# A change to a kernel

A Trainium2 kernel in raw Bass for eight cores. Each change is traced through the code before it is run; then its result is given, and at the end why.

## The inputs

From the reference program:

~~~python
kernel_name = 'mk_recurrent_d1_jaxref_r8_1d55e1'
_drawn_inputs = setup_inputs
def setup_inputs(seed: int=0):
    np.random.seed(seed)
    _w = jnp.asarray
    def _L0_attn_setup():
        import jax, jax.numpy as jnp
        import numpy as np
        B, L, D, H = (2, 256, 128, 16)
        Dh = D // H
        key = jax.random.key(seed)
        kx, kq, kk, kv, ko = jax.random.split(key, 5)
        scale = 1.0 / np.sqrt(D)
        return {'x': jax.random.normal(kx, (B, L, D), dtype=jnp.float32), 'Wq': jax.random.normal(kq, (D, H, Dh), dtype=jnp.float32) * scale, 'Wk': jax.random.normal(kk, (D, H, Dh), dtype=jnp.float32) * scale, 'Wv': jax.random.normal(kv, (D, H, Dh), dtype=jnp.float32) * scale, 'Wout': jax.random.normal(ko, (H, Dh, D), dtype=jnp.float32) * (1.0 / np.sqrt(D))}
    _L0_attn_in = _L0_attn_setup()
    def _L0_ffn_setup():
        import jax, jax.numpy as jnp
        import numpy as np
        DIM = 128
        HIDDEN = 384
        SCALE = 1.0 / 127.0
        def _dequant(w_int, dtype):
            return w_int.astype(dtype) * jnp.asarray(SCALE, dtype)
        key = jax.random.key(seed)
        k_x, k_g, k_u, k_d = jax.random.split(key, 4)
        x = jax.random.normal(k_x, (4, 256, DIM), dtype=jnp.float32)
        w_gate = jax.random.randint(k_g, (HIDDEN, DIM), -127, 128, dtype=jnp.int32)
        w_up = jax.random.randint(k_u, (HIDDEN, DIM), -127, 128, dtype=jnp.int32)
        w_down = jax.random.randint(k_d, (DIM, HIDDEN), -127, 128, dtype=jnp.int32)
        return {'x': x, 'w_gate': w_gate, 'w_up': w_up, 'w_down': w_down}
    _L0_ffn_in = _L0_ffn_setup()
    _d = {'L0_attn_x': _L0_attn_in['x'], 'L0_attn_Wq': _L0_attn_in['Wq'], 'L0_attn_Wk': _L0_attn_in['Wk'], 'L0_attn_Wv': _L0_attn_in['Wv'], 'L0_attn_Wout': _L0_attn_in['Wout'], 'L0_ffn_w_gate': _L0_ffn_in['w_gate'], 'L0_ffn_w_up': _L0_ffn_in['w_up'], 'L0_ffn_w_down': _L0_ffn_in['w_down']}
    _x0 = _d['L0_attn_x']
    _d['L0_attn_x'] = jax.random.normal(jax.random.fold_in(jax.random.key(seed), 1), (16, 512, 128), dtype=_x0.dtype)
    del _x0
    return _d
def setup_inputs(seed=0):
    import zlib
    import numpy as np
    out = dict(_drawn_inputs(seed))
    spreads = {}
    factors = {}
    for name, (base, spread) in spreads.items():
        noise = np.random.default_rng([zlib.crc32(name.encode()), seed]).standard_normal(out[name].shape)
        drawn = base * np.exp(spread * noise) if base else spread * noise
        out[name] = jnp.asarray(drawn.astype(out[name].dtype))
    for name, factor in factors.items():
        out[name] = (out[name] * factor).astype(out[name].dtype)
    return out
~~~

## The kernel

This version passes the check below. Parts that the changes do not touch are left out, as marked.

~~~python
from contextlib import ExitStack
import concourse.bass as bass
from concourse import mybir
F32 = mybir.dt.float32
BF16 = mybir.dt.bfloat16
I32 = mybir.dt.int32
ACT = mybir.ActivationFunctionType
ALU = mybir.AluOpType
AXIS_X = mybir.AxisListType.X
CORES = 8
BATCHES, L, D, H = 16, 512, 128, 16
NB = BATCHES // CORES
E = D // H
HID = 384
T = L // 128
HC = HID // 128
SL = H // 2
QUARTERS = 4
N_Q = NB * QUARTERS
PAIRS = [(0, 0), (0, 1), (1, 0), (1, 1), (0, 2), (2, 0)]
MAX_ROW, MAX_STEP = 6, 32
G = 64
GROUPS = L // G
MASKED = -3.0e38
TWO_ONES = 1.0019378662109375
SCALE = 1.0 / 127.0
EPS = 1e-5
NEWTON = 3
WARM_UP = 8
TILES = [([7], slice(7, 8)), ([6, 0], slice(6, 8)), ([5, 1], slice(5, 8, 2)), ([4, 2], slice(4, 8, 3)), ([3], slice(3, 4))]
N_T = len(TILES)
PASS2 = [[(0, 0, 0)], [(1, 0, 0)], [(0, 1, 0), (0, 3, 384)], [(1, 1, 0), (1, 3, 384)], [(0, 2, 0), (1, 2, 256)]]
UNITS = 2 * len(PASS2)
MASKS = 7
MASKS_FOR = (2, 6, 7, 6)
STEPS = 10
BEHIND = 8
ATTEND_AT = {7: (0, 0, L), 11: (1, 128, L), 13: (3, 384, L), 14: (2, 256, L)}
ATTEND_LAST = {9: (0, 0, L), 11: (1, 128, L), 13: (3, 384, L), 14: (2, 256, L)}
def start1(n):
    return STEPS * n
def start2(n):
    return start1(n + 1) + BEHIND
LAST = start2(N_Q - 1) + 24
NORMS = [(half, 0, T) for half in range(2 * NB - 1)] + [(2 * NB - 1, 0, T // 2), (2 * NB - 1, T // 2, T)]
OUTS = [(b, 0, T) for b in range(NB - 1)] + [(NB - 1, 0, T // 2), (NB - 1, T // 2, T)]
O_EV_AT = {start2(2 * half + 1) + (14 if t1 == T else 11): p for p, (half, t0, t1) in enumerate(NORMS)}
BEFORE = [(("xT", 0), "m"), (("qk", 0, 0), "a0"), (("qk", 0, 1), "a1"), (("gate", 0, 0), "s0"), (("up", 0, 0), "s1"),
          (("gate", 0, 1), "o"), (("xT", 1), "m"), (("qk", 1, 0), "b0"), (("qk", 1, 1), "b1"), (("up", 0, 1), "m")]
FILL = [(("gate", 0, 2), "s0"), (("up", 0, 2), "s1"), (("v", 0), "o"), (("v", 1), "m"),
        (("gate", 1, 0), "s0"), (("up", 1, 0), "s1"), (("gate", 1, 1), "o"), (("up", 1, 1), "m"),
        (("gate", 1, 2), "s0"), (("up", 1, 2), "s1"), (("down", 0), "o")]
def make_jobs():
    at = {}
    for step, job in enumerate(FILL):
        at.setdefault(step, []).append(job)
    for n in range(N_Q):
        at.setdefault(start1(n + 1) + 1, []).append((("max", n), "m"))
    at.setdefault(start1(2) + 5, []).append((("down", 1), "m"))
    for p, (half, t0, t1) in enumerate(NORMS):
        k = start2(2 * half + 1)
        if t1 - t0 == T:
            at.setdefault(k + 16, []).append((("o_nat", p), "m"))
        else:
            at.setdefault(k + 16 if t0 else k + 12, []).append((("o_nat", p), "a0" if t0 else "m"))
    for q, (b, t0, t1) in enumerate(OUTS):
        k = start2(QUARTERS * (b + 1) - 1)
        if t1 - t0 == T:
            at.setdefault(k + 18, []).append((("oT", q), "m"))
            at.setdefault(k + 20, []).append((("out", q), "m"))
        else:
            at.setdefault(k + 18 if t0 else k + 15, []).append((("oT", q), "a0" if t0 else "m"))
            at.setdefault(k + 19 if t0 else k + 17, []).append((("out", q), "a0" if t0 else "m"))
    return at
JOBS = make_jobs()
ORDER = BEFORE + [job for step in sorted(JOBS) for job in JOBS[step]]
BANK = dict(ORDER)
TURNS = {bank: [name for name, b in ORDER if b == bank] for bank in ("m", "a0", "a1", "b0", "b1", "s0", "s1", "o")}
FIRST = {name for name, _ in BEFORE + FILL}
def build(nc, x, wq, wk, wv, wout, wg, wu, wd, out):
    ctx = ExitStack()
    with ctx:
        def sb(name, shape, dt=F32):
            return ctx.enter_context(nc.sbuf_tensor(name, shape, dt))
        def pb(name, banks=1):
            return ctx.enter_context(nc.psum_tensor(name, [128, banks, 512], F32))
        def sem(name):
            return ctx.enter_context(nc.semaphore(name))
# ... lines 89 to 93 left out
        ident, ident_b = sb("ident", [128, 128]), sb("ident_b", [128, 128], BF16)
        diag_f, diag = sb("diag_f", [128, G]), sb("diag", [128, 2, G], BF16)
        spare = sb("spare", [128, 2])
        x_nat = [sb(f"x_nat{b}", [128, T, D]) for b in range(NB)]
        x_hat = [sb(f"x_hat{b}", [128, T, D]) for b in range(NB)]
        xT = [sb(f"xT{b}", [128, L]) for b in range(NB)]
# ... lines 100 to 102 left out
        parts = [sb(f"parts{b}", [128, 2, 3, L], BF16) for b in range(NB)]
        rest = [sb(f"rest{b}", [128, 2, L]) for b in range(NB)]
        stack = [sb(f"stack{b}", [128, 2 * SL, L], BF16) for b in range(NB)]
# ... lines 106 to 109 left out
        probs = [sb(f"probs{n}", [128, UNITS, L]) for n in range(2)]
        o_ev = [sb(f"o_ev{n}", [128, L]) for n in range(2)]
        rden = [sb(f"rden{n}", [128, T, 8]) for n in range(2)]
        o_norm = [sb(f"o_norm{b}", [128, T, 2, 8, E]) for b in range(NB)]
        oT = [sb(f"oT{b}", [128, L]) for b in range(NB)]
# ... lines 115 to 117 left out
        g_out = [sb(f"g_out{b}", [128, L]) for b in range(NB)]
        y_sb = [sb(f"y_sb{b}", [128, L]) for b in range(NB)]
        s1 = [pb(f"s1_{n}", 2) for n in range(2)]
        s2 = [pb(f"s2_{n}") for n in range(2)]
        ov_bank, m_bank = pb("ov"), pb("mb")
        ov = ov_bank[:, 0, :]
        bank = {"a0": s1[0][:, 0, :], "a1": s1[0][:, 1, :], "b0": s1[1][:, 0, :], "b1": s1[1][:, 1, :],
                "s0": s2[0][:, 0, :], "s1": s2[1][:, 0, :], "o": ov, "m": m_bank[:, 0, :]}
        x_in, x1_in, w_qk, w_gu, w_v, w_d, w_o = (sem(n) for n in ("x_in", "x1_in", "w_qk", "w_gu", "w_v", "w_d", "w_o"))
        ident_set, ident_ready, identb_ready, diag_ready = (sem(n) for n in ("ident_set", "ident_ready", "identb_ready", "diag_ready"))
        q_set, k_set = [sem(f"q_set{b}") for b in range(NB)], [sem(f"k_set{b}") for b in range(NB)]
# ... lines 129 to 131 left out
        xhat = [sem(f"xhat{b}_ready") for b in range(NB)]
        xT_out = sem("xT_out")
        hi_out, mid_out, r1_done, lo_done = (sem(n) for n in ("hi_out", "mid_out", "r1_done", "lo_done"))
        stack_in = [sem(f"stack_in{b}") for b in range(NB)]
        s1_full, s1_red = sem("s1_full"), sem("s1_red")
        nm_ready, mT_out, m_in = sem("nm_ready"), sem("mT_out"), [sem(f"m_in{n}") for n in range(2)]
        s2_full, exp_done, masked, pv_done, ov_out = (sem(n) for n in ("s2_full", "exp_done", "masked", "pv_done", "ov_out"))
        silu_done, up_out, h_done, tf_done, g_done = (sem(n) for n in ("silu_done", "up_out", "h_done", "tf_done", "g_done"))
        rden_done, on_ready, oT_out, sg_done, y_done, stored = (
            sem(n) for n in ("rden_done", "on_ready", "oT_out", "sg_done", "y_done", "stored"))
        full = {n: sem(f"{n}_full") for n in ("xT", "qk", "v", "gate", "up", "down", "max", "o_nat", "oT", "out")}
        def number(name):
            kind, b, c = (*name, 0)[:3]
            return {"qk": 2 * b + c, "gate": HC * b + c, "up": HC * b + c}.get(kind, b) + 1
        def await_full(eng, name):
            eng.wait_ge(full[name[0]], number(name))
            return bank[BANK[name]]
        def read_out(name):
            return {"xT": xT_out, "qk": r1_done, "v": v_out, "gate": silu_done, "up": up_out, "down": g_done,
                    "max": mT_out, "o_nat": on_ready, "oT": oT_out, "out": sg_done}[name[0]], number(name)
        def tokens(t, b):
            return t[b].rearrange("(t p) d -> p t d", p=128)
        def step_of_pass2(k):
            n, i = divmod(k - start2(0), STEPS)
            return (n, i) if 0 <= n < N_Q and i < UNITS else None
        pitch, parts_pitch = 2 * SL * L, 6 * L
        def spread(eng, b, pair):
            i, j = PAIRS[pair]
            src = bass.AP(parts[b], i * L, [[parts_pitch, 128], [(3 + j - i) * L, 2], [1, L]])
            dst = bass.AP(stack[b], pair * pitch, [[8 * pitch, 16], [L, 2 * SL], [1, L]])
            eng.dma_start(dst, src).then_inc(stack_in[b], 16)
        def blocks_of(b, u):
            return stack[b][:, u::2, :].bitcast(F32)
        block = ctx.enter_context(nc.Block())
        @block.sync
        def _(sp):
            sp.dma_start(x_nat[0][:, :, :], tokens(x, 0)).then_inc(x_in, 16)
            sp.dma_start(wqk_sb[0][:, :], wq[:, :]).then_inc(w_qk, 16)
            sp.dma_start(wqk_sb[1][:, :], wk[:, :]).then_inc(w_qk, 16)
            sp.dma_start(x_nat[1][:, :, :], tokens(x, 1)).then_inc(x1_in, 16)
            for b in range(NB):
                sp.wait_ge(q_set[b], 1)
                sp.wait_ge(k_set[b], 1)
                for pairs, ready in (((0,), hi_out), ((1, 2, 3), mid_out), ((4, 5), lo_done)):
                    sp.wait_ge(ready, 2 * b + 2)
                    for pair in pairs:
                        spread(sp, b, pair)
            def send_max(n):
                b, g = divmod(n, QUARTERS)
                sp.wait_ge(mT_out, n + 1)
                for d in range(2):
                    dst = bass.AP(stack[b], MAX_ROW * pitch + 2 * (2 * g + d) * L, [[MAX_STEP * pitch, 4], [G, GROUPS], [1, G]])
                    src = bass.AP(mT_sb, (n % 2) * 128 + d * G, [[256, 4 * GROUPS], [1, G]])
                    sp.dma_start(dst, src).then_inc(m_in[n % 2], 16)
            def store(q):
                b, t0, t1 = OUTS[q]
                sp.wait_ge(y_done, q + 1)
                sp.dma_start(tokens(out, b)[:, t0:t1, :],
                             y_sb[b][:, :].rearrange("p (t d) -> p t d", t=T)[:, t0:t1, :]).then_inc(stored, 16)
            for n in range(N_Q):
                send_max(n)
                if n == 6:
                    store(0)
            for q in range(1, len(OUTS)):
                store(q)
            sp.wait_ge(stored, 16 * len(OUTS))
        @block.gpsimd
        def _(pool):
# ... lines 200 to 226 left out
            def hidden(b, c):
                n = HC * b + c + 1
                pool.wait_ge(silu_done, n)
                pool.wait_ge(up_out, n)
                nc.gpsimd.tensor_tensor(hT[b][:, c, :], hT[b][:, c, :], gate_s[b][:, c, :], ALU.mult).then_inc(h_done, 1)
            def mask(n, r):
                pool.wait_ge(exp_done, UNITS * n + 2 * r + 2)
                pair = probs[n % 2][:, 2 * r:2 * r + 2, :].rearrange("p u (n c) -> p u n c", c=128)
                if r < 2:
                    blocks = [pair[:, :, 0, :]]
                elif r < 4:
                    blocks = [pair[:, 0, 0::3, :], pair[:, 1, 0::3, :]]
                else:
                    blocks = [pair[:, :, :, :].rearrange("p u n c -> p (u n) c")[:, 0::2, :]]
                for part in blocks:
                    nc.gpsimd.affine_select(out=part, in_=part, compare_op=ALU.is_ge, fill=0.0, base=0,
                                            pattern=[[0, part.shape[1]], [1, 128]],
                                            channel_multiplier=-1).then_inc(masked, 1)
# ... lines 245 to 248 left out
            for b in range(NB):
                for c in range(HC):
                    hidden(b, c)
            for k in range(LAST):
                at = step_of_pass2(k)
                if at and at[1] % 2:
                    mask(at[0], at[1] // 2)
        @block.scalar
        def _(act):
            def copy(dst, src):
                return nc.scalar.activation(dst, src, ACT.Copy)
            act.dma_start(wg_int[:, :], wg[:, :]).then_inc(w_gu, 16)
            act.dma_start(wu_int[:, :], wu[:, :]).then_inc(w_gu, 16)
            act.dma_start(wv_sb[:, :], wv[:, :]).then_inc(w_v, 16)
            act.dma_start(wd_int[:, :, :], wd.rearrange("(c p) d -> p c d", p=128)).then_inc(w_d, 16)
# ... lines 264 to 266 left out
            def high(b, u):
                copy(parts[b][:, u, 0, :], await_full(act, ("qk", b, u))).then_inc(hi_out, 1)
            def middle(b, u):
                act.wait_ge(r1_done, 2 * b + u + 1)
                copy(parts[b][:, u, 1, :], rest[b][:, u, :]).then_inc(mid_out, 1)
# ... lines 272 to 293 left out
            def exponent(n, i):
                m = UNITS * n + i
                if i == 0 and n >= 2:
                    act.wait_ge(pv_done, T * (n - 1))
                act.wait_ge(s2_full, m + 1)
                nc.scalar.activation(probs[n % 2][:, i, :], s2[m % 2][:, 0, :], ACT.Exp,
                                     scale=float(E) ** -0.5).then_inc(exp_done, 1)
            read(("xT", 0))
            act.wait_ge(w_gu, 32)
            nc.scalar.activation(wg_f[:, :], wg_int[:, :], ACT.Copy, scale=SCALE)
            nc.scalar.activation(wu_f[:, :], wu_int[:, :], ACT.Copy, scale=SCALE).then_inc(gu_scaled, 1)
            high(0, 0)
            high(0, 1)
            middle(0, 0)
            middle(0, 1)
            read(("xT", 1))
            read(("gate", 0, 0))
            read(("up", 0, 0))
            high(1, 0)
            high(1, 1)
            read(("gate", 0, 1))
            middle(1, 0)
            middle(1, 1)
            read(("up", 0, 1))
            act.wait_ge(w_d, 16)
            nc.scalar.activation(wd_f[:, :, :], wd_int[:, :, :], ACT.Copy, scale=SCALE).then_inc(wd_scaled, 1)
            act.wait_ge(w_o, 16)
            nc.scalar.activation(wo_sb[:, :], wo_nat[:, :], ACT.Copy, scale=0.5).then_inc(wo_scaled, 1)
            for k in range(LAST):
                at = step_of_pass2(k)
                if at:
                    exponent(*at)
                for name, _ in JOBS.get(k, []):
                    read(name)
                if k in O_EV_AT:
                    p = O_EV_AT[k]
                    half, t0, t1 = NORMS[p]
                    act.wait_ge(pv_done, 2 * T * half + T + t1)
                    if half >= 2:
                        act.wait_ge(full["o_nat"], half - 1)
                    copy(o_ev[half % 2][:, 128 * t0:128 * t1], ov[:, 128 * t0:128 * t1]).then_inc(ov_out, 1)
        @block.vector
        def _(dve):
            nc.vector.memset(blocks_of(0, 0), 0.0).then_inc(q_set[0], 1)
# ... lines 338 to 343 left out
            def normalise(b):
                for t in range(T):
                    last = nc.vector.bn_stats(stats[b][:, t, :], x_nat[b][:, t, :])
                chained(last)
                for t in range(T):
                    last = nc.vector.bn_aggr(moments[b][:, t, :], stats[b][:, t, :])
                chained(last)
                v, y, w = var_e[b], rstd[b], newt[b]
                chained(nc.vector.tensor_scalar(v[:, :], moments[b][:, :, 1], EPS, None, ALU.add))
                chained(nc.vector.tensor_scalar(y[:, :].bitcast(I32), v[:, :].bitcast(I32),
                                                -0.5, float(0x5F3759DF), ALU.mult, ALU.add))
                for _ in range(NEWTON):
                    chained(nc.vector.tensor_tensor(w[:, :], y[:, :], y[:, :], ALU.mult))
                    chained(nc.vector.scalar_tensor_tensor(w[:, :], w[:, :], -0.5, v[:, :], ALU.mult, ALU.mult))
                    chained(nc.vector.scalar_tensor_tensor(y[:, :], w[:, :], 1.5, y[:, :], ALU.add, ALU.mult))
                for t in range(T):
                    nc.vector.tensor_scalar(x_hat[b][:, t, :], x_nat[b][:, t, :], moments[b][:, t, 0:1], y[:, t:t + 1],
                                            ALU.subtract, ALU.mult).then_inc(xhat[b], 1)
            dve.wait_ge(x_in, 16)
            normalise(0)
            dve.wait_ge(x1_in, 16)
            normalise(1)
            def reduce_tile(n, t):
                m = N_T * n + t
                dve.wait_ge(s1_full, m + 1)
                if t == 0 and n >= 2:
                    dve.wait_ge(nm_ready, 2 * (n - 1))
                col = 0
                for group in TILES[t][0]:
                    width = G * (group + 1)
                    last = nc.vector.tensor_reduce(rowmax[:, n % 2, :, group], s1[m % 2][:, :, col:col + width],
                                                   AXIS_X, ALU.max)
                    col += width
                last.then_inc(s1_red, 1)
            def split_max(n):
                dve.wait_ge(s1_red, N_T * (n + 1))
                if n >= 2:
                    dve.wait_ge(full["max"], n - 1)
                nc.vector.tensor_scalar(negmax[:, n % 2, :, 0, :], rowmax[:, n % 2], -1.0, None, ALU.mult).then_inc(nm_ready, 1)
                dve.wait_ge(nm_ready, 2 * n + 1)
                nc.vector.scalar_tensor_tensor(negmax[:, n % 2, :, 1, :], rowmax[:, n % 2], -1.0, negmax[:, n % 2, :, 0, :],
                                               ALU.mult, ALU.subtract).then_inc(nm_ready, 1)
            def split_r1(b, u):
                src = await_full(dve, ("qk", b, u))
                dve.wait_ge(hi_out, 2 * b + u + 1)
                nc.vector.tensor_tensor(rest[b][:, u, :], src, parts[b][:, u, 0, :], ALU.subtract).then_inc(r1_done, 1)
            def split_lo(b, u):
                dve.wait_ge(mid_out, 2 * b + u + 1)
                nc.vector.tensor_tensor(parts[b][:, u, 2, :], rest[b][:, u, :], parts[b][:, u, 1, :],
                                        ALU.subtract).then_inc(lo_done, 1)
            def read(name):
                kind = name[0]
                if kind == "max":
                    n = name[1]
                    src = await_full(dve, name)
                    if n >= 2:
# ... lines 400 to 403 left out
                    dve.wait_ge(tf_done, name[1] + 1)
                    nc.vector.scalar_tensor_tensor(g_out[name[1]][:, :], tanh_f[:, :], 1.0, src,
                                                   ALU.add, ALU.mult).then_inc(g_done, 1)
                elif kind == "o_nat":
                    p = name[1]
                    half, t0, t1 = NORMS[p]
                    b, f = divmod(half, 2)
# ... lines 411 to 428 left out
                for split in (split_r1, split_lo):
                    for u in range(2):
                        split(b, u)
            for k in range(LAST):
                n, i = divmod(k, STEPS)
                if i == 0 and 1 <= n <= N_Q:
                    split_max(n - 1)
                if n < N_Q and i % 2 == 0:
                    reduce_tile(n, i // 2)
                for name, _ in JOBS.get(k - 1, []) if k else []:
                    read(name)
        @block.tensor
        def _(pe):
            mm = nc.tensor.matmul
            def transposes(name, dst, tile, t0=0, t1=T, ready=None):
                for t in range(t0, t1):
                    if ready is not None:
                        pe.wait_ge(ready, t + 1)
                    last = nc.tensor.transpose(dst[:, 128 * t:128 * t + 128], tile(t), ident[:, :])
                last.then_inc(full[name[0]], 1)
            def make(name):
                kind, b = name[0], name[1]
                where = BANK[name]
                dst = bank[where]
                turn = TURNS[where].index(name)
                if turn and (TURNS[where][turn - 1] not in FIRST or name in FIRST or where == "m"):
                    pe.wait_ge(*read_out(TURNS[where][turn - 1]))
                elif turn:
                    pe.wait_ge(s1_red, N_T * N_Q)
                if kind == "xT":
                    pe.wait_ge(ident_ready, 1)
                    transposes(name, dst, lambda t: x_hat[b][:, t, :], ready=xhat[b])
# ... lines 461 to 481 left out
                            last = mm(dst[:, 128 * t:128 * t + 128], hT[b][:, c, 128 * t:128 * t + 128], wd_f[:, c, :],
                                      start=c == 0, stop=c == HC - 1)
                    last.then_inc(full[kind], 1)
                elif kind == "max":
                    n = name[1]
                    pe.wait_ge(identb_ready, 1)
                    pe.wait_ge(nm_ready, 2 * n + 2)
                    mm(dst[0:32, 0:128], negmax[:, n % 2].rearrange("p s a g -> p (s a g)"), ident_b[:, :],
                       start=True, stop=True).then_inc(full[kind], 1)
                elif kind == "o_nat":
                    half, t0, t1 = NORMS[name[1]]
                    pe.wait_ge(ov_out, name[1] + 1)
                    transposes(name, dst, lambda t: o_ev[half % 2][:, 128 * t:128 * t + 128], t0, t1)
# ... lines 495 to 506 left out
            def pass1(n, t):
                b, g = divmod(n, QUARTERS)
                m = N_T * n + t
                if n == 0 and t == 0:
                    pe.wait_ge(identb_ready, 1)
                    pe.wait_ge(diag_ready, 2)
                    pe.wait_ge(r1_done, 2)
                if n == 0 and t == 1:
                    pe.wait_ge(r1_done, 4)
                if g == 0 and t == 0:
                    pe.wait_ge(stack_in[b], 16 * len(PAIRS))
                if m >= 2:
                    pe.wait_ge(s1_red, m - 1)
                groups, chunks = TILES[t]
                col = 0
                for group in groups:
# ... lines 523 to 538 left out
            def pass2(n, i):
                r, side = divmod(i, 2)
                b, g = divmod(n, QUARTERS)
                m = UNITS * n + i
                if m < 2:
                    pe.wait_ge(*read_out(TURNS[("s0", "s1")[m]][-1]))
                if i == 0:
                    pe.wait_ge(m_in[n % 2], 32 * (n // 2 + 1))
                if m >= 2:
                    pe.wait_ge(exp_done, m - 1)
                rows = slice(G * side, G * side + G)
                for d, j, col in PASS2[r]:
                    slot = 2 * g + d
                    for h in range(2):
                        last = mm(s2[m % 2][G * h:G * h + G, 0, col:col + L - 128 * j],
                                  stack[b][rows, 2 * slot + 1, 128 * j + G * h:128 * j + G * h + G],
                                  stack[b][rows, 2 * slot, 128 * j:L], start=True, stop=True)
                last.then_inc(s2_full, 1)
            def attend(n, j, q0, q1):
                b, g = divmod(n, QUARTERS)
                f, sub = divmod(g, 2)
                if j == 0 and g == 0:
                    pe.wait_ge(v_out, b + 1)
                if j == 0 and n == 0:
                    pe.wait_ge(*read_out(TURNS["o"][-1]))
                if j == 0 and sub == 0 and n:
                    pe.wait_ge(ov_out, n // 2)
                pe.wait_ge(masked, MASKS * n + MASKS_FOR[j])
                for c in range(4):
                    d, side = divmod(c, 2)
                    r, col = {0: (d, 0), 1: (2 + d, 0), 2: (4, 256 * d), 3: (2 + d, 384)}[j]
                    col += q0 - 128 * j
                    last = mm(ov[32 * c:32 * c + 32, q0:q1], v_cols[b][:, j, f, sub, c, :],
                              probs[n % 2][:, 2 * r + side, col:col + q1 - q0],
                              start=sub == 0 and j == 0, stop=sub == 1 and j == 2, skip_group_check=True)
                if q1 == L:
                    last.then_inc(pv_done, 1)
            pe.wait_ge(ident_ready, 1)
            for _ in range(WARM_UP):
                mm(ov[:, 0:128], ident[:, :], ident[:, :], start=True, stop=True)
            for name, _ in BEFORE:
                make(name)
            for k in range(LAST):
                n, i = divmod(k, STEPS)
                if n < N_Q and i % 2 == 0:
                    pass1(n, i // 2)
                at = step_of_pass2(k)
                if at:
                    pass2(*at)
                for n in range(N_Q):
                    attend_at = ATTEND_LAST if n == N_Q - 1 else ATTEND_AT
                    if k - start2(n) in attend_at:
                        attend(n, *attend_at[k - start2(n)])
                for name, _ in JOBS.get(k, []):
                    make(name)
_INS = ["L0_attn_x", "L0_attn_Wq", "L0_attn_Wk", "L0_attn_Wv", "L0_attn_Wout",
        "L0_ffn_w_gate", "L0_ffn_w_up", "L0_ffn_w_down"]
def kernel(**inputs):
    import concourse.bacc as _bacc
    import numpy as _np
    from concourse import mybir as _mybir
    from concourse.bass_utils import run_bass_kernel_spmd as _run
    def by_slot(w):
        return w.reshape(D, 2, 2, 2, 2, E).transpose(0, 3, 5, 1, 4, 2).reshape(D, D)
    a = {name: _np.asarray(inputs[name]) for name in _INS}
    laid = {
        "wq": by_slot(a["L0_attn_Wq"]), "wk": by_slot(a["L0_attn_Wk"]), "wv": a["L0_attn_Wv"].reshape(D, D),
# ... lines 606 to 612 left out
    args = [nc.dram_tensor(f"in_{name}", maps[0][f"in_{name}"].shape, _mybir.dt.from_np(maps[0][f"in_{name}"].dtype),
                           kind="ExternalInput").ap() for name in ("x", *laid)]
    args.append(nc.dram_tensor("y", (NB, L, D), _mybir.dt.float32, kind="ExternalOutput").ap())
# ... lines 616 to 619 left out
~~~

## The check

Each version is built for the chip and then run in the instruction-level simulator with its race detector on. The run must end, and the outputs must be finite and agree with the reference within bounds. A version can fail by a data race, a semaphore race, a deadlock, NaN or inf, wrong values, a read of memory that it has not written, or a refusal by the build. The simulator fills memory that was never written with NaN and refuses most reads of bytes that still belong to an earlier tile.

## Change 1, to the kernel above

~~~diff
--- before.py
+++ after.py
@@ -26,57 +26,61 @@
 SCALE = 1.0 / 127.0
 EPS = 1e-5
 NEWTON = 3
-WARM_UP = 8
+WARM_UP = 18
+RING = 3
 TILES = [([7], slice(7, 8)), ([6, 0], slice(6, 8)), ([5, 1], slice(5, 8, 2)), ([4, 2], slice(4, 8, 3)), ([3], slice(3, 4))]
 N_T = len(TILES)
 PASS2 = [[(0, 0, 0)], [(1, 0, 0)], [(0, 1, 0), (0, 3, 384)], [(1, 1, 0), (1, 3, 384)], [(0, 2, 0), (1, 2, 256)]]
 UNITS = 2 * len(PASS2)
 MASKS = 7
 MASKS_FOR = (2, 6, 7, 6)
-STEPS = 10
-BEHIND = 8
-ATTEND_AT = {7: (0, 0, L), 11: (1, 128, L), 13: (3, 384, L), 14: (2, 256, L)}
-ATTEND_LAST = {9: (0, 0, L), 11: (1, 128, L), 13: (3, 384, L), 14: (2, 256, L)}
-def start1(n):
-    return STEPS * n
-def start2(n):
-    return start1(n + 1) + BEHIND
-LAST = start2(N_Q - 1) + 24
+ATTENDS = [(0, 0, L), (1, 128, L), (3, 384, L), (2, 256, L)]
+N_A = len(ATTENDS)
 NORMS = [(half, 0, T) for half in range(2 * NB - 1)] + [(2 * NB - 1, 0, T // 2), (2 * NB - 1, T // 2, T)]
 OUTS = [(b, 0, T) for b in range(NB - 1)] + [(NB - 1, 0, T // 2), (NB - 1, T // 2, T)]
-O_EV_AT = {start2(2 * half + 1) + (14 if t1 == T else 11): p for p, (half, t0, t1) in enumerate(NORMS)}
-BEFORE = [(("xT", 0), "m"), (("qk", 0, 0), "a0"), (("qk", 0, 1), "a1"), (("gate", 0, 0), "s0"), (("up", 0, 0), "s1"),
-          (("gate", 0, 1), "o"), (("xT", 1), "m"), (("qk", 1, 0), "b0"), (("qk", 1, 1), "b1"), (("up", 0, 1), "m")]
-FILL = [(("gate", 0, 2), "s0"), (("up", 0, 2), "s1"), (("v", 0), "o"), (("v", 1), "m"),
-        (("gate", 1, 0), "s0"), (("up", 1, 0), "s1"), (("gate", 1, 1), "o"), (("up", 1, 1), "m"),
-        (("gate", 1, 2), "s0"), (("up", 1, 2), "s1"), (("down", 0), "o")]
-def make_jobs():
-    at = {}
-    for step, job in enumerate(FILL):
-        at.setdefault(step, []).append(job)
-    for n in range(N_Q):
-        at.setdefault(start1(n + 1) + 1, []).append((("max", n), "m"))
-    at.setdefault(start1(2) + 5, []).append((("down", 1), "m"))
-    for p, (half, t0, t1) in enumerate(NORMS):
-        k = start2(2 * half + 1)
-        if t1 - t0 == T:
-            at.setdefault(k + 16, []).append((("o_nat", p), "m"))
+HEAD = """xT0 q0@a0 k0@a1 gate0.0 up0.0 gate0.1@o xT1 q1@b0 k1@b1 up0.1 gate0.2 up0.2@o"""
+BODY = """
+row v0 gate1.0 row up1.0@o gate1.1 row up1.1 row gate1.2 up1.2@o row v1
+row mx row down0 row row down1 row key key
+row key key mx row key key row key key at row key key row key key at
+row key key at mx row key at key ev row key key on at row key key row key key at
+row key key at mx row key at key row key key at row key key row key key at
+row key key at mx row key at key ev row key key on at row oT key key row out key key at
+row key key at mx row key at key row key key at row key key row key key at
+row key key at mx row key at key ev row key key on at row key key row key key at
+key key at mx key at key key key at key key key key at
+key key at key at key key key at key key at ev on@b0 at oT@b1 at ev out@b0 on@a0 oT@a1 out@a0
+"""
+def parse(text, count):
+    for word in text.split():
+        word, _, where = word.partition("@")
+        kind = word.rstrip("0123456789.")
+        if len(kind) < len(word):
+            b, _, c = word[len(kind):].partition(".")
+            name = ("qk", int(b), "qk".index(kind)) if kind in "qk" else (kind, int(b), int(c)) if c else (kind, int(b))
         else:
-            at.setdefault(k + 16 if t0 else k + 12, []).append((("o_nat", p), "a0" if t0 else "m"))
-    for q, (b, t0, t1) in enumerate(OUTS):
-        k = start2(QUARTERS * (b + 1) - 1)
-        if t1 - t0 == T:
-            at.setdefault(k + 18, []).append((("oT", q), "m"))
-            at.setdefault(k + 20, []).append((("out", q), "m"))
-        else:
-            at.setdefault(k + 18 if t0 else k + 15, []).append((("oT", q), "a0" if t0 else "m"))
-            at.setdefault(k + 19 if t0 else k + 17, []).append((("out", q), "a0" if t0 else "m"))
-    return at
-JOBS = make_jobs()
-ORDER = BEFORE + [job for step in sorted(JOBS) for job in JOBS[step]]
-BANK = dict(ORDER)
-TURNS = {bank: [name for name, b in ORDER if b == bank] for bank in ("m", "a0", "a1", "b0", "b1", "s0", "s1", "o")}
-FIRST = {name for name, _ in BEFORE + FILL}
+            name = (kind, count.setdefault(kind, 0))
+            count[kind] += 1
+        if kind == "row":
+            where = "ab"[name[1] % 2]
+        yield name, where or ("" if kind in ("at", "ev") else "r")
+COUNT = {}
+BEFORE = list(parse(HEAD, COUNT))
+ORDER = list(parse(BODY, COUNT))
+LAST_P1 = max(k for k, (name, _) in enumerate(ORDER) if name[0] == "row")
+def make_banks():
+    bank_of, before, last, turn = {}, {}, {}, 0
+    for name, where in BEFORE + ORDER:
+        if not where:
+            continue
+        if where == "r":
+            where, turn = f"r{turn % RING}", turn + 1
+        bank_of[name] = where
+        before[name] = [last[w] for w in ((where + "0", where + "1") if name[0] == "row" else (where,)) if w in last]
+        for w in ((where + "0", where + "1") if name[0] == "row" else (where,)):
+            last[w] = name
+    return bank_of, before, last
+BANK, IN_BANK_BEFORE, LAST_IN_BANK = make_banks()
 def build(nc, x, wq, wk, wv, wout, wg, wu, wd, out):
     ctx = ExitStack()
     with ctx:
@@ -118,11 +122,11 @@
         g_out = [sb(f"g_out{b}", [128, L]) for b in range(NB)]
         y_sb = [sb(f"y_sb{b}", [128, L]) for b in range(NB)]
         s1 = [pb(f"s1_{n}", 2) for n in range(2)]
-        s2 = [pb(f"s2_{n}") for n in range(2)]
-        ov_bank, m_bank = pb("ov"), pb("mb")
+        s2 = [pb(f"s2_{n}") for n in range(RING)]
+        ov_bank = pb("ov")
         ov = ov_bank[:, 0, :]
         bank = {"a0": s1[0][:, 0, :], "a1": s1[0][:, 1, :], "b0": s1[1][:, 0, :], "b1": s1[1][:, 1, :],
-                "s0": s2[0][:, 0, :], "s1": s2[1][:, 0, :], "o": ov, "m": m_bank[:, 0, :]}
+                "o": ov, **{f"r{n}": s2[n][:, 0, :] for n in range(RING)}}
         x_in, x1_in, w_qk, w_gu, w_v, w_d, w_o = (sem(n) for n in ("x_in", "x1_in", "w_qk", "w_gu", "w_v", "w_d", "w_o"))
         ident_set, ident_ready, identb_ready, diag_ready = (sem(n) for n in ("ident_set", "ident_ready", "identb_ready", "diag_ready"))
         q_set, k_set = [sem(f"q_set{b}") for b in range(NB)], [sem(f"k_set{b}") for b in range(NB)]
@@ -132,14 +136,14 @@
         xhat = [sem(f"xhat{b}_ready") for b in range(NB)]
         xT_out = sem("xT_out")
         hi_out, mid_out, r1_done, lo_done = (sem(n) for n in ("hi_out", "mid_out", "r1_done", "lo_done"))
-        stack_in = [sem(f"stack_in{b}") for b in range(NB)]
+        stack_in = [[sem(f"stack_in{b}_{half}") for half in range(2)] for b in range(NB)]
         s1_full, s1_red = sem("s1_full"), sem("s1_red")
         nm_ready, mT_out, m_in = sem("nm_ready"), sem("mT_out"), [sem(f"m_in{n}") for n in range(2)]
         s2_full, exp_done, masked, pv_done, ov_out = (sem(n) for n in ("s2_full", "exp_done", "masked", "pv_done", "ov_out"))
         silu_done, up_out, h_done, tf_done, g_done = (sem(n) for n in ("silu_done", "up_out", "h_done", "tf_done", "g_done"))
         rden_done, on_ready, oT_out, sg_done, y_done, stored = (
             sem(n) for n in ("rden_done", "on_ready", "oT_out", "sg_done", "y_done", "stored"))
-        full = {n: sem(f"{n}_full") for n in ("xT", "qk", "v", "gate", "up", "down", "max", "o_nat", "oT", "out")}
+        full = {n: sem(f"{n}_full") for n in ("xT", "qk", "v", "gate", "up", "down", "mx", "on", "oT", "out")}
         def number(name):
             kind, b, c = (*name, 0)[:3]
             return {"qk": 2 * b + c, "gate": HC * b + c, "up": HC * b + c}.get(kind, b) + 1
@@ -148,34 +152,33 @@
             return bank[BANK[name]]
         def read_out(name):
             return {"xT": xT_out, "qk": r1_done, "v": v_out, "gate": silu_done, "up": up_out, "down": g_done,
-                    "max": mT_out, "o_nat": on_ready, "oT": oT_out, "out": sg_done}[name[0]], number(name)
+                    "mx": mT_out, "on": on_ready, "oT": oT_out, "out": sg_done, "row": s1_red, "key": exp_done}[name[0]], number(name)
         def tokens(t, b):
             return t[b].rearrange("(t p) d -> p t d", p=128)
-        def step_of_pass2(k):
-            n, i = divmod(k - start2(0), STEPS)
-            return (n, i) if 0 <= n < N_Q and i < UNITS else None
+        def attends_until(half, t1):
+            return N_A * (2 * half + 1) + max(i for i, (_, q0, _) in enumerate(ATTENDS) if q0 < 128 * t1) + 1
         pitch, parts_pitch = 2 * SL * L, 6 * L
-        def spread(eng, b, pair):
+        def spread(eng, b, half, pair):
             i, j = PAIRS[pair]
-            src = bass.AP(parts[b], i * L, [[parts_pitch, 128], [(3 + j - i) * L, 2], [1, L]])
-            dst = bass.AP(stack[b], pair * pitch, [[8 * pitch, 16], [L, 2 * SL], [1, L]])
-            eng.dma_start(dst, src).then_inc(stack_in[b], 16)
+            src = bass.AP(parts[b], 64 * half * parts_pitch + i * L, [[parts_pitch, 64], [(3 + j - i) * L, 2], [1, L]])
+            dst = bass.AP(stack[b], pair * pitch + SL * half * L, [[8 * pitch, 16], [L, SL], [1, L]])
+            eng.dma_start(dst, src).then_inc(stack_in[b][half], 16)
         def blocks_of(b, u):
             return stack[b][:, u::2, :].bitcast(F32)
         block = ctx.enter_context(nc.Block())
         @block.sync
         def _(sp):
-            sp.dma_start(x_nat[0][:, :, :], tokens(x, 0)).then_inc(x_in, 16)
+            sp.dma_start(x_nat[0][:, 0:T // 2, :], tokens(x, 0)[:, 0:T // 2, :]).then_inc(x_in, 16)
             sp.dma_start(wqk_sb[0][:, :], wq[:, :]).then_inc(w_qk, 16)
             sp.dma_start(wqk_sb[1][:, :], wk[:, :]).then_inc(w_qk, 16)
             sp.dma_start(x_nat[1][:, :, :], tokens(x, 1)).then_inc(x1_in, 16)
-            for b in range(NB):
+            def spread_half(b, half):
                 sp.wait_ge(q_set[b], 1)
                 sp.wait_ge(k_set[b], 1)
                 for pairs, ready in (((0,), hi_out), ((1, 2, 3), mid_out), ((4, 5), lo_done)):
                     sp.wait_ge(ready, 2 * b + 2)
                     for pair in pairs:
-                        spread(sp, b, pair)
+                        spread(sp, b, half, pair)
             def send_max(n):
                 b, g = divmod(n, QUARTERS)
                 sp.wait_ge(mT_out, n + 1)
@@ -188,8 +191,13 @@
                 sp.wait_ge(y_done, q + 1)
                 sp.dma_start(tokens(out, b)[:, t0:t1, :],
                              y_sb[b][:, :].rearrange("p (t d) -> p t d", t=T)[:, t0:t1, :]).then_inc(stored, 16)
+            spread_half(0, 0)
+            spread_half(0, 1)
+            spread_half(1, 0)
             for n in range(N_Q):
                 send_max(n)
+                if n == 0:
+                    spread_half(1, 1)
                 if n == 6:
                     store(0)
             for q in range(1, len(OUTS)):
@@ -249,14 +257,14 @@
             for b in range(NB):
                 for c in range(HC):
                     hidden(b, c)
-            for k in range(LAST):
-                at = step_of_pass2(k)
-                if at and at[1] % 2:
-                    mask(at[0], at[1] // 2)
+            for n in range(N_Q):
+                for r in range(len(PASS2)):
+                    mask(n, r)
         @block.scalar
         def _(act):
             def copy(dst, src):
                 return nc.scalar.activation(dst, src, ACT.Copy)
+            act.dma_start(x_nat[0][:, T // 2:T, :], tokens(x, 0)[:, T // 2:T, :]).then_inc(x_in, 16)
             act.dma_start(wg_int[:, :], wg[:, :]).then_inc(w_gu, 16)
             act.dma_start(wu_int[:, :], wu[:, :]).then_inc(w_gu, 16)
             act.dma_start(wv_sb[:, :], wv[:, :]).then_inc(w_v, 16)
@@ -294,44 +302,44 @@
             def exponent(n, i):
                 m = UNITS * n + i
                 if i == 0 and n >= 2:
-                    act.wait_ge(pv_done, T * (n - 1))
+                    act.wait_ge(pv_done, N_A * (n - 1))
                 act.wait_ge(s2_full, m + 1)
-                nc.scalar.activation(probs[n % 2][:, i, :], s2[m % 2][:, 0, :], ACT.Exp,
+                nc.scalar.activation(probs[n % 2][:, i, :], bank[BANK["key", m]], ACT.Exp,
                                      scale=float(E) ** -0.5).then_inc(exp_done, 1)
-            read(("xT", 0))
             act.wait_ge(w_gu, 32)
             nc.scalar.activation(wg_f[:, :], wg_int[:, :], ACT.Copy, scale=SCALE)
             nc.scalar.activation(wu_f[:, :], wu_int[:, :], ACT.Copy, scale=SCALE).then_inc(gu_scaled, 1)
+            read(("xT", 0))
             high(0, 0)
             high(0, 1)
             middle(0, 0)
             middle(0, 1)
-            read(("xT", 1))
             read(("gate", 0, 0))
             read(("up", 0, 0))
+            read(("xT", 1))
+            read(("gate", 0, 1))
             high(1, 0)
             high(1, 1)
-            read(("gate", 0, 1))
             middle(1, 0)
             middle(1, 1)
             read(("up", 0, 1))
+            read(("gate", 0, 2))
+            read(("up", 0, 2))
             act.wait_ge(w_d, 16)
             nc.scalar.activation(wd_f[:, :, :], wd_int[:, :, :], ACT.Copy, scale=SCALE).then_inc(wd_scaled, 1)
             act.wait_ge(w_o, 16)
             nc.scalar.activation(wo_sb[:, :], wo_nat[:, :], ACT.Copy, scale=0.5).then_inc(wo_scaled, 1)
-            for k in range(LAST):
-                at = step_of_pass2(k)
-                if at:
-                    exponent(*at)
-                for name, _ in JOBS.get(k, []):
+            for name, _ in ORDER:
+                if name[0] == "key":
+                    exponent(*divmod(name[1], UNITS))
+                elif name[0] == "ev":
+                    half, t0, t1 = NORMS[name[1]]
+                    act.wait_ge(pv_done, attends_until(half, t1))
+                    if half >= 2:
+                        act.wait_ge(full["on"], half - 1)
+                    copy(o_ev[half % 2][:, 128 * t0:128 * t1], ov[:, 128 * t0:128 * t1]).then_inc(ov_out, 1)
+                else:
                     read(name)
-                if k in O_EV_AT:
-                    p = O_EV_AT[k]
-                    half, t0, t1 = NORMS[p]
-                    act.wait_ge(pv_done, 2 * T * half + T + t1)
-                    if half >= 2:
-                        act.wait_ge(full["o_nat"], half - 1)
-                    copy(o_ev[half % 2][:, 128 * t0:128 * t1], ov[:, 128 * t0:128 * t1]).then_inc(ov_out, 1)
         @block.vector
         def _(dve):
             nc.vector.memset(blocks_of(0, 0), 0.0).then_inc(q_set[0], 1)
@@ -359,7 +367,7 @@
                 for t in range(T):
                     nc.vector.tensor_scalar(x_hat[b][:, t, :], x_nat[b][:, t, :], moments[b][:, t, 0:1], y[:, t:t + 1],
                                             ALU.subtract, ALU.mult).then_inc(xhat[b], 1)
-            dve.wait_ge(x_in, 16)
+            dve.wait_ge(x_in, 32)
             normalise(0)
             dve.wait_ge(x1_in, 16)
             normalise(1)
@@ -378,7 +386,7 @@
             def split_max(n):
                 dve.wait_ge(s1_red, N_T * (n + 1))
                 if n >= 2:
-                    dve.wait_ge(full["max"], n - 1)
+                    dve.wait_ge(full["mx"], n - 1)
                 nc.vector.tensor_scalar(negmax[:, n % 2, :, 0, :], rowmax[:, n % 2], -1.0, None, ALU.mult).then_inc(nm_ready, 1)
                 dve.wait_ge(nm_ready, 2 * n + 1)
                 nc.vector.scalar_tensor_tensor(negmax[:, n % 2, :, 1, :], rowmax[:, n % 2], -1.0, negmax[:, n % 2, :, 0, :],
@@ -393,7 +401,7 @@
                                         ALU.subtract).then_inc(lo_done, 1)
             def read(name):
                 kind = name[0]
-                if kind == "max":
+                if kind == "mx":
                     n = name[1]
                     src = await_full(dve, name)
                     if n >= 2:
@@ -404,7 +412,7 @@
                     dve.wait_ge(tf_done, name[1] + 1)
                     nc.vector.scalar_tensor_tensor(g_out[name[1]][:, :], tanh_f[:, :], 1.0, src,
                                                    ALU.add, ALU.mult).then_inc(g_done, 1)
-                elif kind == "o_nat":
+                elif kind == "on":
                     p = name[1]
                     half, t0, t1 = NORMS[p]
                     b, f = divmod(half, 2)
@@ -429,14 +437,19 @@
                 for split in (split_r1, split_lo):
                     for u in range(2):
                         split(b, u)
-            for k in range(LAST):
-                n, i = divmod(k, STEPS)
-                if i == 0 and 1 <= n <= N_Q:
-                    split_max(n - 1)
-                if n < N_Q and i % 2 == 0:
-                    reduce_tile(n, i // 2)
-                for name, _ in JOBS.get(k - 1, []) if k else []:
-                    read(name)
+            made = []
+            for k, (name, _) in enumerate(ORDER):
+                if name[0] == "row":
+                    n, t = divmod(name[1], N_T)
+                    reduce_tile(n, t)
+                    if t == N_T - 1:
+                        split_max(n)
+                else:
+                    made.append(name)
+                if name[0] == "row" or k > LAST_P1:
+                    for name in made:
+                        read(name)
+                    made = []
         @block.tensor
         def _(pe):
             mm = nc.tensor.matmul
@@ -446,15 +459,13 @@
                         pe.wait_ge(ready, t + 1)
                     last = nc.tensor.transpose(dst[:, 128 * t:128 * t + 128], tile(t), ident[:, :])
                 last.then_inc(full[name[0]], 1)
+            def await_free(name):
+                for held in IN_BANK_BEFORE[name]:
+                    pe.wait_ge(*read_out(held))
             def make(name):
                 kind, b = name[0], name[1]
-                where = BANK[name]
-                dst = bank[where]
-                turn = TURNS[where].index(name)
-                if turn and (TURNS[where][turn - 1] not in FIRST or name in FIRST or where == "m"):
-                    pe.wait_ge(*read_out(TURNS[where][turn - 1]))
-                elif turn:
-                    pe.wait_ge(s1_red, N_T * N_Q)
+                dst = bank[BANK[name]]
+                await_free(name)
                 if kind == "xT":
                     pe.wait_ge(ident_ready, 1)
                     transposes(name, dst, lambda t: x_hat[b][:, t, :], ready=xhat[b])
@@ -482,13 +493,13 @@
                             last = mm(dst[:, 128 * t:128 * t + 128], hT[b][:, c, 128 * t:128 * t + 128], wd_f[:, c, :],
                                       start=c == 0, stop=c == HC - 1)
                     last.then_inc(full[kind], 1)
-                elif kind == "max":
+                elif kind == "mx":
                     n = name[1]
                     pe.wait_ge(identb_ready, 1)
                     pe.wait_ge(nm_ready, 2 * n + 2)
                     mm(dst[0:32, 0:128], negmax[:, n % 2].rearrange("p s a g -> p (s a g)"), ident_b[:, :],
                        start=True, stop=True).then_inc(full[kind], 1)
-                elif kind == "o_nat":
+                elif kind == "on":
                     half, t0, t1 = NORMS[name[1]]
                     pe.wait_ge(ov_out, name[1] + 1)
                     transposes(name, dst, lambda t: o_ev[half % 2][:, 128 * t:128 * t + 128], t0, t1)
@@ -507,16 +518,12 @@
             def pass1(n, t):
                 b, g = divmod(n, QUARTERS)
                 m = N_T * n + t
-                if n == 0 and t == 0:
+                if m == 0:
                     pe.wait_ge(identb_ready, 1)
                     pe.wait_ge(diag_ready, 2)
-                    pe.wait_ge(r1_done, 2)
-                if n == 0 and t == 1:
-                    pe.wait_ge(r1_done, 4)
-                if g == 0 and t == 0:
-                    pe.wait_ge(stack_in[b], 16 * len(PAIRS))
-                if m >= 2:
-                    pe.wait_ge(s1_red, m - 1)
+                if g % 2 == 0 and t == 0:
+                    pe.wait_ge(stack_in[b][g // 2], 16 * len(PAIRS))
+                await_free(("row", m))
                 groups, chunks = TILES[t]
                 col = 0
                 for group in groups:
@@ -540,28 +547,27 @@
                 r, side = divmod(i, 2)
                 b, g = divmod(n, QUARTERS)
                 m = UNITS * n + i
-                if m < 2:
-                    pe.wait_ge(*read_out(TURNS[("s0", "s1")[m]][-1]))
                 if i == 0:
                     pe.wait_ge(m_in[n % 2], 32 * (n // 2 + 1))
-                if m >= 2:
-                    pe.wait_ge(exp_done, m - 1)
+                await_free(("key", m))
+                dst = bank[BANK["key", m]]
                 rows = slice(G * side, G * side + G)
                 for d, j, col in PASS2[r]:
                     slot = 2 * g + d
                     for h in range(2):
-                        last = mm(s2[m % 2][G * h:G * h + G, 0, col:col + L - 128 * j],
+                        last = mm(dst[G * h:G * h + G, col:col + L - 128 * j],
                                   stack[b][rows, 2 * slot + 1, 128 * j + G * h:128 * j + G * h + G],
                                   stack[b][rows, 2 * slot, 128 * j:L], start=True, stop=True)
                 last.then_inc(s2_full, 1)
-            def attend(n, j, q0, q1):
+            def attend(n, i):
+                j, q0, q1 = ATTENDS[i]
                 b, g = divmod(n, QUARTERS)
                 f, sub = divmod(g, 2)
-                if j == 0 and g == 0:
+                if i == 0 and g == 0:
                     pe.wait_ge(v_out, b + 1)
-                if j == 0 and n == 0:
-                    pe.wait_ge(*read_out(TURNS["o"][-1]))
-                if j == 0 and sub == 0 and n:
+                if i == 0 and n == 0:
+                    pe.wait_ge(*read_out(LAST_IN_BANK["o"]))
+                if i == 0 and sub == 0 and n:
                     pe.wait_ge(ov_out, n // 2)
                 pe.wait_ge(masked, MASKS * n + MASKS_FOR[j])
                 for c in range(4):
@@ -571,25 +577,22 @@
                     last = mm(ov[32 * c:32 * c + 32, q0:q1], v_cols[b][:, j, f, sub, c, :],
                               probs[n % 2][:, 2 * r + side, col:col + q1 - q0],
                               start=sub == 0 and j == 0, stop=sub == 1 and j == 2, skip_group_check=True)
-                if q1 == L:
-                    last.then_inc(pv_done, 1)
+                last.then_inc(pv_done, 1)
             pe.wait_ge(ident_ready, 1)
+            halves = ident[:, :].bitcast(BF16)
             for _ in range(WARM_UP):
-                mm(ov[:, 0:128], ident[:, :], ident[:, :], start=True, stop=True)
+                mm(ov[:, 0:256], halves[:, 0:128], halves, start=True, stop=True)
             for name, _ in BEFORE:
                 make(name)
-            for k in range(LAST):
-                n, i = divmod(k, STEPS)
-                if n < N_Q and i % 2 == 0:
-                    pass1(n, i // 2)
-                at = step_of_pass2(k)
-                if at:
-                    pass2(*at)
-                for n in range(N_Q):
-                    attend_at = ATTEND_LAST if n == N_Q - 1 else ATTEND_AT
-                    if k - start2(n) in attend_at:
-                        attend(n, *attend_at[k - start2(n)])
-                for name, _ in JOBS.get(k, []):
+            for name, _ in ORDER:
+                if name[0] == "row":
+                    pass1(*divmod(name[1], N_T))
+                elif name[0] == "key":
+                    pass2(*divmod(name[1], UNITS))
+                elif name[0] == "at":
+                    n, i = divmod(name[1], N_A)
+                    attend(n, i)
+                elif name[0] != "ev":
                     make(name)
 _INS = ["L0_attn_x", "L0_attn_Wq", "L0_attn_Wk", "L0_attn_Wv", "L0_attn_Wout",
         "L0_ffn_w_gate", "L0_ffn_w_up", "L0_ffn_w_down"]
@@ -599,7 +602,7 @@
     from concourse import mybir as _mybir
     from concourse.bass_utils import run_bass_kernel_spmd as _run
     def by_slot(w):
-        return w.reshape(D, 2, 2, 2, 2, E).transpose(0, 3, 5, 1, 4, 2).reshape(D, D)
+        return w.reshape(D, 2, 2, 2, 2, E).transpose(0, 1, 3, 5, 4, 2).reshape(D, D)
     a = {name: _np.asarray(inputs[name]) for name in _INS}
     laid = {
         "wq": by_slot(a["L0_attn_Wq"]), "wk": by_slot(a["L0_attn_Wk"]), "wv": a["L0_attn_Wv"].reshape(D, D),
~~~

### Trace

1. The diff in order.
- Constants: `WARM_UP` 18, `RING = 3`. The step arithmetic gives way to `HEAD` and `BODY`, parsed into `BEFORE` and `ORDER`.
- `make_banks`: deals banks, using r0..r2 as a ring, a and b for rows, and o.
- PSUM: `s2` has three banks and `m_bank` goes.
- Semaphores: `stack_in` is split by half, and `full` is renamed for `mx` and `on`.
- `spread`: takes 64 partitions per DMA. `by_slot` is permuted.
- `x_nat[0]`: loaded in two halves from two queues, with the wait at 32.
- Engine loops: ACT, DVE and PE follow `ORDER`. `pv_done` counts every attend, N_A = 4 per quarter.
- Waits: bank waits go through `await_free`.
- Warm-up: uses a BF16 view of `ident`, writing 256 columns.

2. PSUM space. `s1` takes 2 × 2 banks, `s2` three, and `ov` one. That is eight banks of 2 KiB, exactly the PSUM of a partition.

3. Does the half spread keep its layout? Before, partition p held (block of 16, slot of 8), and row 2·slot+u of a block was filled. Now `64 * half * parts_pitch` starts at partition 64·half, and 64 partitions × 2 rows give 128 rows. The destination is 16 blocks × `SL` = 8 rows, starting at row 8·half. So p = 64·half + 4·block + s lands in row 8·half + 2s + u, which is slot 4·half + s.
`transpose(0, 1, 3, 5, 4, 2)` puts axis 1 outermost, then side and e, then axes 4 and 2. The slot is therefore (axis 1, axis 4, axis 2), as before. `stack` holds the same head in the same slot, so the untouched V layout still agrees.

4. Is a half awaited before use? Quarter g uses slots 2g and 2g+1, which lie in half g // 2. `if g % 2 == 0 and t == 0: pe.wait_ge(stack_in[b][g // 2], 16 * len(PAIRS))` waits for 96, the total of all six DMAs. Only that full total is awaited, so the partial completions described in the Trainium skill's DMA page cannot satisfy it early. For n = 0, 2, 4 and 6 the semaphores are [0][0], [0][1], [1][0] and [1][1].

5. Can `send_max` collide with the later spread? `spread_half(1, 1)` follows `send_max(0)`, which writes `stack[0]`. Maxima for `stack[1]` start at n = 4, after that spread was issued. They write row 6 of the blocks, while the pairs fill rows 0 to 5. The byte ranges are disjoint.

6. `x_in`: one DMA on SP and one on ACT each add 16, and the only printed wait is `dve.wait_ge(x_in, 32)`. Both must be complete, so no partial count passes it.

7. Warm-up. `halves` is [128, 256] BF16 over `ident`, behind `pe.wait_ge(ident_ready, 1)`. The two BF16 words of 1.0 are finite. The output is 256 FP32 columns of one bank, and `gate0.1@o` later starts afresh on the same queue.

8. Do the first row tiles lose a wait? The `r1_done` waits in `pass1` went. For row 0, `IN_BANK_BEFORE` holds ("qk",0,0) and ("qk",0,1), giving `r1_done` ≥ 1 and 2. For row 1 it gives 3 and 4. `split_r1` itself waits for `hi_out`, so ACT's read of the same bank has also ended. Row m ≥ 2 waits for `s1_red` ≥ m−1, since row m−2 has number m−1. The removed waits are replaced.

9. The ring, first trips. xT0 is r0, gate0.0 r1, up0.0 r2, xT1 r0, up0.1 r1, gate0.2 r2. Next v0 is r0, gate1.0 r1, gate1.1 r2 and up1.1 r0, which waits for `v_out` ≥ 1. ACT reads v0 at its own place in `ORDER`, ahead of up1.1. Then gate1.2 is r1, v1 r2, mx0 r0, down0 r1, down1 r2, key0 r0 and key1 r1. Key0 waits for `mT_out` ≥ 1; DVE reads mx0 after row 6, already issued. Key1 waits for `g_done` ≥ 1, with down0 also followed by a row. ACT's earlier reads in `ORDER` precede its exponents.

10. Does delayed DVE reading block PE later? Any `mx`, `on` or `out` followed by a row is read after that row. After `LAST_P1`, `k > LAST_P1` empties `made` at once, including anything left from the last row. `split_max(n)` waits for `full["mx"]` ≥ n−1, supplied by the earlier mx.

11. Can `m_in` be met by other increments? The wait for n is 32·(n//2+1), and `send_max(n+2)` shares its semaphore. mx(n+2) follows the first key of n on PE: key0 stands before mx2. PE has therefore passed the wait for n before the later send can exist.

12. `pv_done`. `exponent` needs 4(n−1) before reusing `probs[n % 2]`, which is all attends through n−2. For an unsplit half, `attends_until` gives 8(half+1). The on for that half waits for `ov_out`, so eight attends per half must precede it on PE. For the last half with t1 = 2, only attends 0 and 1 have q0 < 256, giving 30; the second ev needs 32.

13. Last trip and bank conflict. The last line ends `at ev on@b0 at oT@b1 at ev out@b0 on@a0 oT@a1 out@a0`. The first ev reads `ov` columns 0:256 on ACT while two attends into the same bank remain. Could they overlap? `on@b0` waits for `ov_out` ≥ 4 on PE before the 31st attend, so the read has ended. The second ev follows attend 32, and PE does not write `ov` again. `on@b0` waits for the final reader of b0 through `s1_red`, and `out@b0` for `on_ready`.

14. Pool runs all `hidden` and then masks in n, r order, matching the cumulative `MASKS_FOR`. ACT's `probs` writes remain ordered by `exp_done`, and the attends by `masked`.

15. The left-out parts of `read`, `make` and `pass1` are not judged. The riskiest access is the split `ov` read beside the last attends, closed by `pe.wait_ge(ov_out, name[1] + 1)` in the intervening on. The residual risk is the hand-written `BODY`, where one misplaced ev or on would block PE against ACT. The forecast is a pass.

Verdict before the run: it passes the check (chance of passing: 66 in 100).

### Result

The version deadlocked.

~~~text
DeadlockException: Deadlock detected!
simulate(): machine quiescent with 51 timeline(s) still parked — deadlock:
  core 0 I-110: parked on SemWait { wait: SyncWait { sync_type: semaphore, id: 135, ant_name: Some("mT_out"), wait_mode: sem_ge_imm, wait_value: Some(4), wait_reg: None }, receive_overhead_ns: 0 }
  core 0 I-1308: parked on SemWait { wait: SyncWait { sync_type: semaphore, id: 142, ant_name: Some("ov_out"), wait_mode: sem_ge_imm, wait_value: Some(1), wait_reg: None }, receive_overhead_ns: 29 }
  core 0 I-198: parked on SemWait { wait: SyncWait { sync_type: semaphore, id: 139, ant_name: Some("exp_done"), wait_mode: sem_ge_imm, wait_value: Some(18), wait_reg: None }, receive_overhead_ns: 35 }
[cut]
~~~

## Trying a fix

The cut message shows three waits. `exp_done` ≥ 18 is Pool in `mask(1, 3)`, `mT_out` ≥ 4 is SP in `send_max(3)`, and `ov_out` ≥ 1 fits PE in on0. In `BODY` only four `at` precede the first `ev`, yet `attends_until(0, T)` gives 8. ACT stops there, before keys 16 and 17. PE stops at on0, before attends 5 to 8 and mx3, so `ov_out` stays 0. The later unsplit evs have the same slip: 12 attends where 16 are needed, and 20 for 24. A repair must put each ev behind its half's last attend and its on behind that, with oT0 and out0 behind on1. Lowering the waits would copy unfinished sums, so the order itself is mended where `ORDER` is formed.

~~~diff
--- before.py
+++ after.py
@@ -68,4 +68,13 @@
 BEFORE = list(parse(HEAD, COUNT))
 ORDER = list(parse(BODY, COUNT))
+def place(name, attend, gap):
+    item = next(job for job in ORDER if job[0] == name)
+    ORDER.remove(item)
+    ORDER.insert([job[0] for job in ORDER].index(("at", attend)) + gap, item)
+for half in range(2 * NB - 1):
+    place(("ev", half), 2 * N_A * (half + 1) - 1, 2)
+    place(("on", half), 2 * N_A * (half + 1), 0)
+place(("oT", 0), 4 * N_A, 2)
+place(("out", 0), 4 * N_A, 6)
 LAST_P1 = max(k for k, (name, _) in enumerate(ORDER) if name[0] == "row")
 def make_banks():
~~~

The evs now follow attends 8, 16 and 24, and each on comes just before the next half's first attend. oT0 and out0 keep a row between each producer and its delayed DVE read, and `make_banks` deals the ring again from the new order. out0 still precedes mx6, so `store(0)` can finish before mx7 is sent. The risk is a second fault in left-out reads or in the half loads, which the deadlock hid. Chance of passing: 77 in 100.

The patched version passed the check.

The run confirms that the cycle is gone and that no second fault in the left-out lines trips the check; the patched version was not run on a chip. The patch cures the fault and leaves the cumulative waits of `ev` and `on` as they are; the bank waits are derived again from the new order. The section's "must put each ev behind its half's last attend" is sufficient but stricter than needed, as the rule below shows. It moves the first three `ev` and `on`, and `oT` and `out` of the first batch, to later places; no run tested a move alone. The entries could equally be moved inside `BODY`.

## Why change 1 failed

ACT stops at an `ev` until `pv_done` has its count, and PE stops at its `on` until `ov_out` has its own. So no attend that the `ev` counts may stand behind the `on` on PE, and nothing that those attends need from ACT may stand behind the `ev`. Here both were broken: attends 5 to 8 stood behind on0, and keys 16 and 17, whose masks attend 6 needs, stood behind ev0. Placing the `ev` behind all the `at` that it counts and the `on` behind the `ev`, as the patch does, is a simple way to keep the rule. The rule comes from the code. Before the change `O_EV_AT` placed an unsplit copy at `start2(2 * half + 1) + 14`, the step of that half's last attend, and `o_nat` two steps later. These are plain semaphore waits in a cycle, so a chip would hang too (not run).

The trace in hindsight. Step 12 stopped short: its check is incomplete. It derived the right need, "8(half+1)", and then said "eight attends per half must precede it on PE", a requirement that it never compared with `BODY`. It checked only the last half, whose 30 and 32 are correct, because 26 attends precede the final line and four more precede its first `ev`.

Counting `at` up to the first `ev` gives 2 + 2 = 4. Step 15 itself quotes the wait that closes the cycle: `pe.wait_ge(ov_out, name[1] + 1)`. All of this was printed.

Step 15 named the right risk, "one misplaced ev or on would block PE against ACT", and left it uncounted. Its choice of the final split as the riskiest access was misplaced. The bank waits of steps 8 and 9 hold, as does the key order of step 11.

To carry over. When a computed schedule is replaced by a hand-written order shared by several engines, count the producers before every entry that waits on a cumulative semaphore, from the first one, and compare with the value it awaits. Where a producer stands later in the order, check that nothing it needs is held behind that wait.
